# # Attention phase: ScalarE and VectorE work reordered within the key-tile slots, with the VectorE half of most filler units moved one slot later

A Trainium2 kernel in raw Bass, reviewed for correctness before it was run.

## The reference

~~~python
import numpy as np
import jax
import jax.numpy as jnp
def _softmax(x, axis=-1):
    return jax.nn.softmax(x, axis=axis)
def _gelu(x):
    return jax.nn.gelu(x, approximate=True)
def _silu(x):
    return jax.nn.silu(x)
def _sigmoid(x):
    return jax.nn.sigmoid(x)
def _layernorm(x, axis=-1, eps=1e-05):
    m = jnp.mean(x, axis=axis, keepdims=True)
    v = jnp.var(x, axis=axis, keepdims=True)
    return (x - m) / jnp.sqrt(v + eps)
def _scatter_add(tgt, idx, src, axis=0):
    return tgt.at[idx].add(src)
def _segment_sum(src, seg, n):
    return jax.ops.segment_sum(src, seg, n)
kernel_name = 'mk_cond_seq_d1_seqx_r2_43efc5'
def setup_inputs(seed: int=0):
    np.random.seed(seed)
    _w = jnp.asarray
    def _rec_inputs():
        import jax
        import jax.numpy as jnp
        _rk = jax.random.key(seed)
        x = 7.22e-05 + 1 * jax.random.normal(jax.random.fold_in(_rk, 1), (8, 512, 512), jnp.float32)
        _lenS = 512 - jax.random.randint(jax.random.fold_in(_rk, 7), (8,), 0, max(1, 512 // 4) + 1, jnp.int32)
        _lenS2 = 512 - jax.random.randint(jax.random.fold_in(_rk, 8), (8,), 0, max(1, 512 // 4) + 1, jnp.int32)
        cond_1024 = 0.0061147 + 1.02565 * jax.random.normal(jax.random.fold_in(_rk, 11), (8, 512), jnp.float32)
        return (x, cond_1024)
    x, cond_1024 = _rec_inputs()
    def _L0_cond_setup():
        import jax, jax.numpy as jnp
        import numpy as np
        D = 512
        H = 16
        HKV = 4
        HD = D // H
        REP = H // HKV
        DFF = 2048
        B, N = (4, 1024)
        EPS = 1e-05
        WSCALE = 0.02
        def _ln(x):
            m = jnp.mean(x, axis=-1, keepdims=True)
            v = jnp.mean(jnp.square(x - m), axis=-1, keepdims=True)
            return (x - m) * jax.lax.rsqrt(v + EPS)
        def _gqa_attn(h, wq, wk, wv, wo):
            b, n, d = h.shape
            q = (h @ wq.T).reshape(b, n, HKV, REP, HD)
            k = (h @ wk.T).reshape(b, n, HKV, HD)
            v = (h @ wv.T).reshape(b, n, HKV, HD)
            scores = jnp.einsum('bqgrh,bkgh->bgrqk', q, k) * (1.0 / np.sqrt(HD))
            a = jax.nn.softmax(scores, axis=-1)
            out = jnp.einsum('bgrqk,bkgh->bqgrh', a, v).reshape(b, n, d)
            return out @ wo.T
        def _mlp(h, w1, b1, w2, b2):
            h = jax.nn.gelu(h @ w1.T + b1, approximate=False)
            return h @ w2.T + b2
        key = jax.random.key(seed)
        ks = jax.random.split(key, 10)
        return {'x': jax.random.normal(ks[0], (B, N, D), jnp.float32), 'c': jax.random.normal(ks[1], (B, D), jnp.float32), 'wq': jax.random.normal(ks[2], (D, D), jnp.float32) * WSCALE, 'wk': jax.random.normal(ks[3], (HKV * HD, D), jnp.float32) * WSCALE, 'wv': jax.random.normal(ks[4], (HKV * HD, D), jnp.float32) * WSCALE, 'wo': jax.random.normal(ks[5], (D, D), jnp.float32) * WSCALE, 'w1': jax.random.normal(ks[6], (DFF, D), jnp.float32) * WSCALE, 'b1': jnp.zeros((DFF,), jnp.float32), 'w2': jax.random.normal(ks[7], (D, DFF), jnp.float32) * WSCALE, 'b2': jnp.zeros((D,), jnp.float32), 'wc': jax.random.normal(ks[8], (6 * D, D), jnp.float32) * WSCALE, 'bc': jnp.zeros((6 * D,), jnp.float32)}
    _L0_cond_all = _L0_cond_setup()
    _L0_cond_in = {k: v for k, v in _L0_cond_all.items() if k in ('wq', 'wk', 'wv', 'wo', 'w1', 'b1', 'w2', 'b2', 'wc', 'bc')}
    del _L0_cond_all
    return {'x': x, 'cond_1024': cond_1024, 'L0_cond_wq': _L0_cond_in['wq'], 'L0_cond_wk': _L0_cond_in['wk'], 'L0_cond_wv': _L0_cond_in['wv'], 'L0_cond_wo': _L0_cond_in['wo'], 'L0_cond_w1': _L0_cond_in['w1'], 'L0_cond_b1': _L0_cond_in['b1'], 'L0_cond_w2': _L0_cond_in['w2'], 'L0_cond_b2': _L0_cond_in['b2'], 'L0_cond_wc': _L0_cond_in['wc'], 'L0_cond_bc': _L0_cond_in['bc']}
def reference(x, cond_1024, L0_cond_wq, L0_cond_wk, L0_cond_wv, L0_cond_wo, L0_cond_w1, L0_cond_b1, L0_cond_w2, L0_cond_b2, L0_cond_wc, L0_cond_bc):
    import jax
    import jax.numpy as jnp
    def _L0_cond_ref(x, c, wq, wk, wv, wo, w1, b1, w2, b2, wc, bc):
        import jax, jax.numpy as jnp
        import numpy as np
        D = 512
        H = 16
        HKV = 4
        HD = D // H
        REP = H // HKV
        DFF = 2048
        B, N = (4, 1024)
        EPS = 1e-05
        WSCALE = 0.02
        def _ln(x):
            m = jnp.mean(x, axis=-1, keepdims=True)
            v = jnp.mean(jnp.square(x - m), axis=-1, keepdims=True)
            return (x - m) * jax.lax.rsqrt(v + EPS)
        def _gqa_attn(h, wq, wk, wv, wo):
            b, n, d = h.shape
            q = (h @ wq.T).reshape(b, n, HKV, REP, HD)
            k = (h @ wk.T).reshape(b, n, HKV, HD)
            v = (h @ wv.T).reshape(b, n, HKV, HD)
            scores = jnp.einsum('bqgrh,bkgh->bgrqk', q, k) * (1.0 / np.sqrt(HD))
            a = jax.nn.softmax(scores, axis=-1)
            out = jnp.einsum('bgrqk,bkgh->bqgrh', a, v).reshape(b, n, d)
            return out @ wo.T
        def _mlp(h, w1, b1, w2, b2):
            h = jax.nn.gelu(h @ w1.T + b1, approximate=False)
            return h @ w2.T + b2
        cond = jax.nn.silu(c) @ wc.T + bc
        sh1, sc1, g1, sh2, sc2, g2 = jnp.split(cond, 6, axis=-1)
        sh1, sc1, g1 = (sh1[:, None], sc1[:, None], g1[:, None])
        sh2, sc2, g2 = (sh2[:, None], sc2[:, None], g2[:, None])
        h = _ln(x) * (1.0 + sc1) + sh1
        x = x + g1 * _gqa_attn(h, wq, wk, wv, wo)
        h = _ln(x) * (1.0 + sc2) + sh2
        x = x + g2 * _mlp(h, w1, b1, w2, b2)
        return x
    x = _L0_cond_ref(x, cond_1024, L0_cond_wq, L0_cond_wk, L0_cond_wv, L0_cond_wo, L0_cond_w1, L0_cond_b1, L0_cond_w2, L0_cond_b2, L0_cond_wc, L0_cond_bc)
    return x
_drawn_inputs = setup_inputs
def setup_inputs(seed=0):
    import zlib
    import numpy as np
    out = dict(_drawn_inputs(seed))
    spreads = {'L0_cond_b1': (0.0, 0.542), 'L0_cond_b2': (0.0, 0.31), 'L0_cond_bc': (0.0, 0.1)}
    factors = {'L0_cond_wq': 8.0, 'L0_cond_wk': 8.0, 'L0_cond_wv': 2.97, 'L0_cond_wo': 3.152}
    for name, (base, spread) in spreads.items():
        noise = np.random.default_rng([zlib.crc32(name.encode()), seed]).standard_normal(out[name].shape)
        drawn = base * np.exp(spread * noise) if base else spread * noise
        out[name] = jnp.asarray(drawn.astype(out[name].dtype))
    for name, factor in factors.items():
        out[name] = (out[name] * factor).astype(out[name].dtype)
    return out
~~~

## The kernel before

This version passed the check below.

Parts that the change does not touch are left out, as marked.

~~~python
import concourse.bass as bass
from concourse import mybir
from contextlib import ExitStack
P = 128
B, N, D = 8, 512, 512
HKV, R, HD = 4, 4, 32
DFF = 2048
TT = N // P
KD = D // P
NJ = DFF // P
NC = 6 * KD
SH1, SC1, G1, SH2, SC2, G2 = (i * KD for i in range(6))
EPS = 1e-5
SCORE_SCALE = 1.0 / float(HD) ** 0.5
STACK = 3 * HD
SHIFT = STACK + 2
FILL = {(0, 0): ["VT", "Q2"], (0, 3): ["Q3"], (1, 0): ["O0"], (1, 1): ["O1"], (1, 2): ["O2"], (1, 3): ["O3", "T0", "T1"],
        (2, 0): ["T2", "T3"], (2, 1): ["K"], (2, 2): ["Q0"], (2, 3): ["Q1"], (3, 3): ["V"]}
ROWS_IN_SLOT = [6, 6, 4, 0]
FIRST_ROW = [sum(ROWS_IN_SLOT[:i]) for i in range(TT)]
TAKER = {"T": "act", "V": "act", "K": "dve", "Q": "dve", "O": "dve"}
def fill(g, kt, has_last, has_next):
    return [n for n in FILL.get((g, kt), [])
            if (has_last or n[0] != "O") and (has_next or n not in ("T0", "T1", "T2", "T3", "K", "Q0", "Q1", "V"))]
class Units:
# ... lines 26 to 54 left out
ROWS = R * TT
def row_no(b, g, i):
    return b * (HKV * (ROWS + 1)) + (g * (ROWS + 1) + i)
def layer_kernel(nc, x, cond, wq, wk, wv, wo, w1, b1, w2, b2, wc, bc, out):
    f32, f32r = mybir.dt.float32, mybir.dt.float32r
    ALU, ACT, AX = mybir.AluOpType, mybir.ActivationFunctionType, mybir.AxisListType
    x1_dram = nc.dram_tensor("x1_scratch", (B, N, D), f32, kind="Internal").ap()
    gate_dram = nc.dram_tensor("gate_scratch", (B, 2, D), f32, kind="Internal").ap()
# ... lines 63 to 66 left out
    with ExitStack() as ctx:
        def sb(stack, name, shape, dt=f32):
            return stack.enter_context(nc.sbuf_tensor(name, shape, dt))
        def ps(stack, name, shape, dt=f32):
            return stack.enter_context(nc.psum_tensor(name, shape, dt))
        def sem(name):
            return ctx.enter_context(nc.semaphore(name))
# ... lines 74 to 89 left out
def prologue(nc, f32, f32r, ALU, ACT, sb, ps, sem, ident, cond_cols, bias_cols, neg_half,
             wq_t, wk_t, wv_t, wo_t, cond, wq, wk, wv, wo, b1, wc, bc, gate_dram):
    with ExitStack() as st:
# ... lines 93 to 118 left out
        def unit_dst(u, half):
            which, kt = w_units[u]
            return w_dst[which][half][:, kt, :] if which in "qo" else w_dst[which][half][:, :, :].rearrange("p k n -> p (k n)")
        with nc.Block() as block:
            @block.sync
# ... lines 124 to 156 left out
            def _(dve):
# ... lines 158 to 174 left out
                for j in range(NC):
                    one = 1.0 if j // KD in (1, 4) else 0.0
                    nc.vector.tensor_scalar(cond_cols[:, :, j], cond_bank[:, j, :], bias_cols[:, j:j + 1], one,
                                            ALU.add, ALU.add).then_inc(cond_ready, 1)
# ... lines 179 to 182 left out
            def _(pe):
# ... lines 184 to 193 left out
                for u, (which, kt) in enumerate(w_units):
# ... lines 195 to 197 left out
                    for i in range(KD):
                        src = (attn_in[which][:, i, kt * P:kt * P + P] if which in "qo"
                               else attn_in[which][:, 0, i * P:i * P + P])
                        last = nc.tensor.transpose(w_bank[u % 2][:, i * P:i * P + P], src, ident[:, :])
                    last.then_inc(w_turned, 1)
# ... lines 203 to 225 left out
def attention(nc, f32, f32r, ALU, ACT, AX, sb, ps, sem, as_f32, seq_dram, ident, cond_cols, neg_half,
              wq_t, wk_t, wv_t, wo_t, x, x1_dram, gate_dram):
    with ExitStack() as st:
# ... lines 229 to 264 left out
        consts_ready = sem("consts_ready")
        x_loaded, stats_done, moments_done, eps_added = sem("x_loaded"), sem("stats_done"), sem("moments_done"), sem("eps_added")
        rstd_ready, shift_ready, normed, cond_copied = sem("rstd_ready"), sem("shift_ready"), sem("normed"), sem("cond_copied")
        h_hi, h_split, k_hi, q_hi = sem("h_hi"), sem("h_split"), sem("k_hi"), sem("q_hi")
# ... lines 269 to 276 left out
        STACKED = 3 * 16
# ... lines 278 to 283 left out
        def queries_stacked(b, g):
            return b * (HKV // 2 * STACKED) + (g // 2 + 1) * STACKED
        def rowed(b, g, has_next):
            if g + 1 < HKV:
                return b, g + 1
            return (b + 1, 0) if has_next else None
        def sequences(eng, before, sequence, after):
            before()
# ... lines 292 to 296 left out
        with nc.Block() as block:
            @block.sync
            def _(sp):
                def load_x(b):
                    sp.dma_start(xa[:, :, :], seq_dram(x, b)).then_inc(x_loaded, 16)
                def load_resid(b):
                    sp.dma_start(gate_now[:, :], gate_dram[bass.ds(b, 1), 0, :].partition_broadcast(P)
# ... lines 304 to 309 left out
                def stack_k(g):
                    for row, part in ((0, 0), (1, 0), (2, 1)):
                        sp.dma_start(as_f32(k_stack[HD * row:HD * row + HD, g, :]),
                                     as_f32(k_part[part][HD * g:HD * g + HD, :])).then_inc(k_stacked[g], 16)
                def stack_q(u, g, heads=range(R)):
                    if 0 in heads:
                        sp.wait_ge(proj_taken["dve"], u.taken(f"Q{g}"))
                    for r in heads:
                        for row, part in ((0, 0), (1, 1), (2, 0)):
                            sp.dma_start(as_f32(q_stack[HD * row:HD * row + HD, g, r, :]),
                                         as_f32(q_part[g % 2][part][HD * r:HD * r + HD, :])).then_inc(q_stacked[g % 2][r], 16)
                def stack_max(b, g):
                    sp.wait_ge(row_taken, row_no(b, g, ROWS) + 1)
                    for part in range(2):
                        row = as_f32(q_stack[STACK + part:STACK + part + 1, g, :, :])
                        sp.dma_start(row.rearrange("o r n -> o (r n)"), as_f32(max_row[part][:, :])).then_inc(max_stacked, 16)
                def before():
                    u = before_units()
# ... lines 328 to 360 left out
            def _(pool):
# ... lines 362 to 364 left out
                def add_probs(b, g, kt):
                    pool.wait_ge(exp_done, exps_no(b, g, kt) + R)
                    if kt > 1:
                        pool.wait_ge(added, group_no(b, g) * (TT - 1) + (kt - 1))
                    first_in = probs[0] if kt == 1 else probs_sum
                    nc.gpsimd.tensor_tensor(probs_sum[:, :, :], first_in[:, :, :], probs[kt][:, :, :],
                                            ALU.add).then_inc(added, 1)
# ... lines 372 to 399 left out
            def _(act):
# ... lines 401 to 418 left out
                def k_high(b, u, is_first=False):
                    act.wait_ge(proj_ready, u.ready("K"))
                    if not is_first:
                        act.wait_ge(k_stacked[HKV - 1], b * STACKED)
                    nc.scalar.activation(k_part[0][:, :], proj_bank[u.bank("K")][:, :], ACT.Copy).then_inc(k_hi, 1)
                def q_high(b, g, u, is_first=False):
                    act.wait_ge(proj_ready, u.ready(f"Q{g}"))
                    if not (is_first and g < 2):
                        for r in range(R):
                            act.wait_ge(q_stacked[g % 2][r], queries_stacked(b, g) - STACKED)
                    nc.scalar.activation(q_part[g % 2][0][:, :], proj_bank[u.bank(f"Q{g}")][:, :], ACT.Copy,
                                         scale=SCORE_SCALE).then_inc(q_hi, 1)
                def take_v(u):
                    act.wait_ge(proj_ready, u.ready("V"))
                    nc.scalar.activation(v_full[:, :], proj_bank[u.bank("V")][:, :], ACT.Copy).then_inc(proj_taken["act"], 1)
                def take_vt(b, u, has_last):
                    act.wait_ge(proj_ready, u.ready("VT"))
                    if has_last:
                        act.wait_ge(pv_done, tile_no(b, 0, 0))
                    nc.scalar.activation(v[:, :, :].rearrange("p t n -> p (t n)"), proj_bank[u.bank("VT")][:, :],
                                         ACT.Copy).then_inc(proj_taken["act"], 1)
                def max_high(b, g, is_first=False):
                    n = row_no(b, g, ROWS)
                    act.wait_ge(row_ready, n + 1)
                    if not is_first:
                        act.wait_ge(max_stacked, group_no(b, g) * 32)
                    nc.scalar.activation(max_row[0][:, :], row_bank[g % 2][0:ROWS, 0:P], ACT.Copy).then_inc(max_hi, 1)
                def exp(b, g, kt, r, has_last):
                    if r == 0 and (has_last or g > 0):
                        act.wait_ge(pv_done, tile_no(b, g, kt) - (TT - 1))
                        act.wait_ge(added, group_no(b, g) * (TT - 1) - (TT - 1) + max(kt, 1))
                    act.wait_ge(keys_scored, exps_no(b, g, kt) + (r + 1))
                    nc.scalar.activation(probs[kt][:, r, :], key_bank[r % 2][:, :], ACT.Exp).then_inc(exp_done, 1)
                def copy_pv(b, g, is_first=False):
                    act.wait_ge(pv_done, tile_no(b, g, TT - 1) + 1)
                    if not is_first:
                        act.wait_ge(attn_scaled, group_no(b, g))
                    nc.scalar.activation(attn_raw[:, :], pv_bank[:, :], ACT.Copy).then_inc(pv_copied, 1)
                def invert(b, g, is_first=False):
                    n = group_no(b, g)
                    act.wait_ge(sums_ready, n + 1)
                    if not is_first:
                        act.wait_ge(refined_done, n)
                    nc.scalar.activation(inverse[:, :], sum_bank[:, :], ACT.Ln).then_inc(log_done, 1)
                    act.wait_ge(log_done, n + 1)
                    nc.scalar.activation(inverse[:, :], inverse[:, :], ACT.Exp, scale=-1.0).then_inc(inverse_ready, 1)
                def attn_high(b, g):
                    act.wait_ge(attn_scaled, group_no(b, g) + 1)
                    nc.scalar.activation(attn[0][:, g, :], attn_full[:, :], ACT.Copy).then_inc(attn_hi, 1)
                def before():
                    u = before_units()
                    nc.scalar.preload_act_table_set("natural_log_exp_and_others")
                    norm(0, range(TT))
                    modulate(0, u, range(KD), is_first=True)
                    k_high(0, u, is_first=True)
                    q_high(0, 0, u, is_first=True)
                    q_high(0, 1, u, is_first=True)
                    take_v(u)
                    max_high(0, 0, is_first=True)
                def slot(b, g, kt, u, has_last, has_next):
                    prev = (b, g - 1) if g > 0 else (b - 1, HKV - 1) if has_last else None
                    first_group = (g == 1 and not has_last)
                    if kt == TT - 1 and rowed(b, g, has_next):
                        max_high(*rowed(b, g, has_next))
                    exp(b, g, kt, 0, has_last)
                    exp(b, g, kt, 1, has_last)
                    if prev and kt == 0:
                        copy_pv(*prev, is_first=first_group)
                    if prev and kt == 2:
                        invert(*prev, is_first=first_group)
                    if prev and kt == 3 and g != 1:
                        attn_high(*prev)
                    if (g, kt) == (2, 0):
                        if has_last:
                            act.wait_ge(proj_ready, u.ready("O3"))
                        attn_high(b, 0)
                    exp(b, g, kt, 2, has_last)
                    exp(b, g, kt, 3, has_last)
                    if has_next and (g, kt) in ((1, 1), (1, 2)):
                        norm(b + 1, range(2 * kt - 2, 2 * kt))
                    for name in fill(g, kt, has_last, has_next):
                        if name == "VT":
                            take_vt(b, u, has_last)
                        elif name == "V":
                            take_v(u)
                        elif name[0] == "T":
                            modulate(b + 1, u, (int(name[1]),))
                        elif name == "K":
                            k_high(b + 1, u)
                        elif name[0] == "Q":
                            q_high(b if name in ("Q2", "Q3") else b + 1, int(name[1]), u)
                def sequence(b, has_last, has_next):
                    u = seq_units(b, has_last, has_next)
                    for g in range(HKV):
                        for kt in range(TT):
                            slot(b, g, kt, u, has_last, has_next)
                def after(b):
                    copy_pv(b, HKV - 1)
                    invert(b, HKV - 1)
                    attn_high(b, HKV - 1)
                sequences(act, before, sequence, after)
            @block.vector
            def _(dve):
                def copy_cond(b):
                    nc.vector.tensor_copy(cond_now[:, :], cond_cols[:, bass.ds(b, 1), :]
                                          .rearrange("p a j -> p (a j)")).then_inc(cond_copied, 1)
                def tile_stats(tiles):
                    for tt in tiles:
                        nc.vector.bn_stats(stats[:, tt, :], xa[:, tt, :]).then_inc(stats_done, 1)
                def moments(b):
                    for tt in range(TT):
                        nc.vector.bn_aggr(mean_var[:, tt, :], stats[:, tt, :]).then_inc(moments_done, 1)
                    dve.wait_ge(moments_done, b * TT + TT)
                    nc.vector.tensor_scalar(var_eps[:, :], mean_var[:, :, 1], EPS, None, ALU.add).then_inc(eps_added, 1)
                def shift_of(b):
                    dve.wait_ge(rstd_ready, b + 1)
                    nc.vector.scalar_tensor_tensor(out=shift_col[:, :], in0=mean_var[:, :, 0], scalar=-1.0,
                                                   in1=rstd[:, :], op0=ALU.mult, op1=ALU.mult).then_inc(shift_ready, 1)
                def h_low(b, tiles):
                    for kt in tiles:
                        dve.wait_ge(h_hi, b * KD + (kt + 1))
                        nc.vector.tensor_tensor(h[1][:, kt, :], h_full[kt % 2][:, :], as_f32(h[0][:, kt, :]),
                                                ALU.subtract).then_inc(h_split, 1)
                def k_low(b, u):
                    dve.wait_ge(k_hi, b + 1)
                    nc.vector.tensor_tensor(k_part[1][:, :], proj_bank[u.bank("K")][:, :], as_f32(k_part[0][:, :]),
                                            ALU.subtract).then_inc(proj_taken["dve"], 1)
                def q_low(b, g, u):
                    dve.wait_ge(q_hi, group_no(b, g) + 1)
                    nc.vector.scalar_tensor_tensor(out=q_part[g % 2][1][:, :], in0=proj_bank[u.bank(f"Q{g}")][:, :],
                                                   scalar=SCORE_SCALE, in1=as_f32(q_part[g % 2][0][:, :]),
                                                   op0=ALU.mult, op1=ALU.subtract).then_inc(proj_taken["dve"], 1)
                def row_max(b, g, i):
                    dve.wait_ge(row_ready, row_no(b, g, i) + 1)
                    nc.vector.tensor_reduce(out=neg_max[:, g % 2, i:i + 1], in_=row_bank[(g + i) % 2][:, :], op=ALU.max,
                                            axis=AX.X, negate=True).then_inc(row_taken, 1)
                def max_low(b, g):
                    dve.wait_ge(max_hi, group_no(b, g) + 1)
                    nc.vector.tensor_tensor(max_row[1][:, :], row_bank[g % 2][0:ROWS, 0:P],
                                            as_f32(max_row[0][:, :]), ALU.subtract).then_inc(row_taken, 1)
                def refine(b, g):
                    n = group_no(b, g) + 1
                    dve.wait_ge(inverse_ready, n)
                    nc.vector.tensor_tensor(refined[:, :], sum_bank[:, :], inverse[:, :], ALU.mult).then_inc(sums_taken, 1)
                    dve.wait_ge(sums_taken, n)
                    nc.vector.scalar_tensor_tensor(out=refined[:, :], in0=refined[:, :], scalar=2.0, in1=inverse[:, :],
                                                   op0=ALU.subtract, op1=ALU.mult).then_inc(refined_done, 1)
                def divide(b, g):
                    n = group_no(b, g) + 1
                    dve.wait_ge(refined_done, n)
                    dve.wait_ge(pv_copied, n)
                    nc.vector.scalar_tensor_tensor(out=attn_full[:, :], in0=attn_raw[:, :], scalar=-1.0, in1=refined[:, :],
                                                   op0=ALU.mult, op1=ALU.mult).then_inc(attn_scaled, 1)
                def attn_low(b, g):
                    dve.wait_ge(attn_hi, group_no(b, g) + 1)
                    nc.vector.tensor_tensor(attn[1][:, g, :], attn_full[:, :], as_f32(attn[0][:, g, :]),
                                            ALU.subtract).then_inc(attn_split, 1)
                def gate(b, tt, u):
                    dve.wait_ge(proj_ready, u.ready(f"O{tt}"))
                    if tt == 0:
                        dve.wait_ge(gate_loaded, b * 16 + 16)
                    if tt >= 2:
                        dve.wait_ge(x1_added, b * TT + (tt - 1))
                    nc.vector.tensor_tensor(gated[tt % 2][:, :], proj_bank[u.bank(f"O{tt}")][:, :], gate_now[:, :],
                                            ALU.mult).then_inc(proj_taken["dve"], 1)
                def before():
                    u = before_units()
                    copy_cond(0)
                    dve.wait_ge(x_loaded, 16)
                    tile_stats(range(TT))
                    dve.wait_ge(stats_done, TT)
                    moments(0)
                    shift_of(0)
                    h_low(0, range(KD))
                    k_low(0, u)
                    q_low(0, 0, u)
                    q_low(0, 1, u)
                    for i in range(ROWS):
                        row_max(0, 0, i)
                    max_low(0, 0)
                def slot(b, g, kt, u, has_last, has_next):
                    prev = (b, g - 1) if g > 0 else (b - 1, HKV - 1) if has_last else None
                    if has_next and (g, kt) == (0, 3):
                        dve.wait_ge(stats_done, b * TT + 2 * TT)
                    if rowed(b, g, has_next):
                        for i in range(FIRST_ROW[kt], FIRST_ROW[kt] + ROWS_IN_SLOT[kt]):
                            row_max(*rowed(b, g, has_next), i)
                        if kt == TT - 1:
                            max_low(*rowed(b, g, has_next))
                    if prev and kt == 3:
                        divide(*prev)
                        if FILL.get((g, 2)) and FILL[g, 2][0][0] == "Q" and has_next:
                            q_low(b + 1, int(FILL[g, 2][0][1]), u)
                    if has_next:
                        if (g, kt) == (0, 1):
                            copy_cond(b + 1)
                            dve.wait_ge(x_loaded, b * 16 + 32)
                            tile_stats((0, 1))
                        if (g, kt) == (0, 2):
                            tile_stats((2, 3))
                        if (g, kt) == (0, 3):
                            moments(b + 1)
                        if (g, kt) == (1, 1):
                            shift_of(b + 1)
                    if prev and kt == 2:
                        refine(*prev)
                    if prev and kt == 3 and g != 1:
                        attn_low(*prev)
                    if (g, kt) == (2, 0):
                        attn_low(b, 0)
                    for name in fill(g, kt, has_last, has_next):
                        if kt == 2 and name[0] == "Q":
                            continue
                        if name[0] == "T":
                            h_low(b + 1, (int(name[1]),))
                        elif name == "K":
                            k_low(b + 1, u)
                        elif name[0] == "Q":
                            q_low(b if name in ("Q2", "Q3") else b + 1, int(name[1]), u)
                        elif name[0] == "O":
                            gate(b - 1, int(name[1]), u)
                def sequence(b, has_last, has_next):
                    u = seq_units(b, has_last, has_next)
                    for g in range(HKV):
                        for kt in range(TT):
                            slot(b, g, kt, u, has_last, has_next)
                def after(b):
                    refine(b, HKV - 1)
                    divide(b, HKV - 1)
                    attn_low(b, HKV - 1)
                    for tt in range(TT):
                        gate(b, tt, after_units())
                sequences(dve, before, sequence, after)
            @block.tensor
            def _(pe):
                def room(u, name):
                    i = u.at[name]
                    if i >= 2:
                        back = u.order[i - 2]
                        pe.wait_ge(proj_taken[TAKER[back[0]]], u.taken(back))
                    elif not (isinstance(u.base["all"], int) and u.base["all"] == 0):
                        for who in ("act", "dve"):
                            pe.wait_ge(proj_taken[who], u.base[who])
                    return proj_bank[u.bank(name)]
                def product(bank, lhs, rhs, half):
                    for kt in range(KD // 2 * half, KD // 2 * (half + 1)):
                        for i, j in ((0, 0), (0, 1), (1, 0)):
                            last = nc.tensor.matmul(bank, lhs(i, kt), rhs(j, kt), start=(kt == 0 and (i, j) == (0, 0)),
                                                    stop=(kt == KD - 1 and (i, j) == (1, 0)))
                    if half == 1:
                        last.then_inc(proj_ready, 1)
                def turn_x(b, kt, u):
                    bank = room(u, f"T{kt}")
                    for tt in range(TT):
                        if kt == 0:
                            pe.wait_ge(normed, b * TT + (tt + 1))
                        last = nc.tensor.transpose(bank[:, tt * P:tt * P + P], xa[:, tt, kt * P:kt * P + P], ident[:, :])
                    last.then_inc(proj_ready, 1)
                def turn_v(u, v_taken):
                    bank = room(u, "VT")
                    pe.wait_ge(proj_taken["act"], v_taken)
                    for tt in range(TT):
                        last = nc.tensor.transpose(bank[:, tt * P:tt * P + P], v_full[:, tt * P:tt * P + P], ident[:, :])
                    last.then_inc(proj_ready, 1)
                def project_k(b, u, half):
                    if half == 0:
                        room(u, "K")
                        pe.wait_ge(h_split, b * KD + KD)
                    product(proj_bank[u.bank("K")][:, :], lambda i, kt: wk_t[i][:, kt, :], lambda j, kt: h[j][:, kt, :], half)
                def project_q(g, u, half):
                    if half == 0:
                        room(u, f"Q{g}")
                    product(proj_bank[u.bank(f"Q{g}")][:, :], lambda i, kt: wq_t[i][:, kt, g * P:g * P + P],
                            lambda j, kt: h[j][:, kt, :], half)
                def project_v(u, half):
                    if half == 0:
                        room(u, "V")
                    product(proj_bank[u.bank("V")][:, :], lambda i, kt: wv_t[i][:, kt, :], lambda j, kt: h[j][:, kt, :], half)
                def project_out(b, tt, u, half):
                    if half == 0:
                        room(u, f"O{tt}")
                        if tt == 0:
                            pe.wait_ge(attn_split, b * HKV + HKV)
                    product(proj_bank[u.bank(f"O{tt}")][:, :], lambda i, g: attn[i][:, g, tt * P:tt * P + P],
                            lambda j, g: wo_t[j][:, g, :], half)
                def rows(b, g, i):
                    if i == 0:
                        pe.wait_ge(k_stacked[g], b * STACKED + STACKED)
                    if i % TT == 0:
                        pe.wait_ge(q_stacked[g % 2][i // TT], queries_stacked(b, g))
                    if not (isinstance(b, int) and b == 0 and g == 0 and i < 2):
                        pe.wait_ge(row_taken, row_no(b, g, i) - 1)
                    r, qt = i // TT, i % TT
# ... lines 712 to 754 left out
                def do(name, half, b, u):
                    if name == "VT":
                        turn_v(u, u.base["act"])
                    elif name[0] == "T":
                        turn_x(b + 1, int(name[1]), u)
                    elif name == "K":
                        project_k(b + 1, u, half)
                    elif name == "V":
                        project_v(u, half)
                    elif name[0] == "Q":
                        project_q(int(name[1]), u, half)
                    else:
                        project_out(b - 1, int(name[1]), u, half)
                def slot(b, g, kt, u, has_last, has_next):
                    prev = (b, g - 1) if g > 0 else (b - 1, HKV - 1) if has_last else None
                    parts = [(name, half) for name in fill(g, kt, has_last, has_next)
                             for half in ((0,) if name[0] == "T" or name == "VT" else (0, 1))]
                    cut = (len(parts) + 1) // 2
                    to_row = list(range(FIRST_ROW[kt], FIRST_ROW[kt] + ROWS_IN_SLOT[kt])) if rowed(b, g, has_next) else []
                    def some_rows(n):
                        for _ in range(min(n, len(to_row))):
                            rows(*rowed(b, g, has_next), to_row.pop(0))
                    scores(b, g, kt, 0, has_last)
                    scores(b, g, kt, 1, has_last)
                    late = (g, kt) == (3, 0)
                    some_rows(0 if late else 2 if len(to_row) > 5 else 1)
                    if kt > 0:
                        if (g, kt) == (0, 1):
                            pe.wait_ge(proj_taken["act"], u.taken("VT"))
                        values(b, g, kt - 1, is_first=not has_last and g == 0)
                    elif prev:
                        values(*prev, TT - 1)
                    some_rows(0 if late else 1)
                    scores(b, g, kt, 2, has_last)
                    scores(b, g, kt, 3, has_last)
# ... lines 790 to 793 left out
                    for name, half in parts[cut:]:
                        do(name, half, b, u)
                    if kt == 1 and prev:
                        sums(*prev, is_first=not has_last and g == 1)
                    some_rows(len(to_row))
                    if kt == TT - 2 and rowed(b, g, has_next):
                        turn_max(*rowed(b, g, has_next))
                def sequence(b, has_last, has_next):
                    u = seq_units(b, has_last, has_next)
                    for g in range(HKV):
                        for kt in range(TT):
                            slot(b, g, kt, u, has_last, has_next)
                def after(b):
                    values(b, HKV - 1, TT - 1)
# ... lines 808 to 812 left out
def mlp(nc, f32, f32r, ALU, ACT, sb, ps, sem, as_f32, seq_dram, ident, cond_cols, bias_cols, neg_half,
        w1, w2, b2, x1_dram, gate_dram, out):
    RING = 3
    with ExitStack() as st:
# ... lines 817 to 838 left out
        w_loaded = [sem(f"w_ring{i}") for i in range(RING)]
        x_loaded, stats_done, moments_done, eps_added = sem("x_loaded2"), sem("stats_done2"), sem("moments_done2"), sem("eps_added2")
        rstd_ready, shift_ready, normed, cond_copied = sem("rstd_ready2"), sem("shift_ready2"), sem("normed2"), sem("cond_copied2")
        turned, turn_free, h_ready, h_hi, h_split = sem("turned"), sem("turn_free"), sem("h_ready2"), sem("h_hi2"), sem("h_split2")
# ... lines 843 to 851 left out
        with nc.Block() as block:
            @block.sync
            def _(sp):
                def body(b, is_first, has_next):
                    if is_first:
                        sp.dma_start(xb[:, :, :], seq_dram(x1_dram, b)).then_inc(x_loaded, 16)
                        sp.dma_start(b2_rows[:, :], b2.rearrange("(a d) -> a d", a=1).partition_broadcast(P).rearrange("p a d -> p (a d)")).then_inc(b2_loaded, 16)
                        for j in range(NJ):
# ... lines 860 to 874 left out
                def load_next(b):
                    sp.wait_ge(turned, b * KD + KD)
                    sp.dma_start(xb[:, :, :], seq_dram(x1_dram, b + 1)).then_inc(x_loaded, 16)
                def store(b):
                    sp.wait_ge(y_added, b * TT + TT)
# ... lines 880 to 945 left out
            def _(dve):
                def tile_stats(b):
                    nc.vector.tensor_copy(cond_now[:, :], cond_cols[:, bass.ds(b, 1), :].rearrange("p a j -> p (a j)")).then_inc(cond_copied, 1)
                    dve.wait_ge(x_loaded, b * 16 + 16)
                    for tt in range(TT):
                        nc.vector.bn_stats(stats[:, tt, :], xb[:, tt, :]).then_inc(stats_done, 1)
                def moments(b):
                    for tt in range(TT):
                        nc.vector.bn_aggr(mean_var[:, tt, :], stats[:, tt, :]).then_inc(moments_done, 1)
                    dve.wait_ge(moments_done, b * TT + TT)
                    nc.vector.tensor_scalar(var_eps[:, :], mean_var[:, :, 1], EPS, None, ALU.add).then_inc(eps_added, 1)
                def shift_of(b):
                    dve.wait_ge(rstd_ready, b + 1)
                    nc.vector.scalar_tensor_tensor(out=shift_col[:, :], in0=mean_var[:, :, 0], scalar=-1.0,
# ... lines 960 to 974 left out
                def split_hidden(b, j, is_first):
# ... lines 976 to 979 left out
                    elif not is_first:
                        dve.wait_ge(*((down_done, b * (NJ - 1)) if j == 0 else (acc_ready, b * TT)))
                    nc.vector.tensor_copy(hidden[j % 2][0][:, :], gelu_full[j % 2][:, :]).then_inc(hid_hi, 1)
                    dve.wait_ge(hid_hi, n)
# ... lines 984 to 991 left out
                def body(b, is_first, has_next):
                    if is_first:
                        tile_stats(0)
                        dve.wait_ge(stats_done, TT)
                        moments(0)
                        shift_of(0)
                        for kt in range(KD):
                            split_h(0, kt)
                        weights_low(0)
                        dve.wait_ge(b2_loaded, 16)
                    for j in range(NJ):
                        if is_first and j + 1 < NJ:
                            weights_low(j + 1)
                        if has_next and j == 6:
                            dve.wait_ge(stats_done, b * TT + 2 * TT)
                        split_hidden(b, j, is_first)
                        if has_next and j == 5:
                            tile_stats(b + 1)
                        if has_next and j == 6:
                            moments(b + 1)
                        if has_next and j == 8:
                            shift_of(b + 1)
                    if has_next:
                        dve.wait_ge(up_ready, b * NJ + NJ)
# ... lines 1016 to 1020 left out
            def _(pe):
                PASSES = ((0, 0), (0, 1), (1, 0))
                def turn_x(b, kt, is_first=False):
# ... lines 1024 to 1026 left out
                    elif kt >= 2:
                        pe.wait_ge(h_ready, b * KD + (kt - 1))
                    else:
                        pe.wait_ge(h_ready, b * KD)
                        pe.wait_ge(w_split, 2 * NJ)
# ... lines 1032 to 1036 left out
                def turn_weights(j):
                    pe.wait_ge(w_loaded[j % RING], 32 * (j // RING) + 32)
                    if j == 0:
                        pe.wait_ge(h_ready, KD)
                    else:
                        pe.wait_ge(w_split, 2 * j - 1)
                    for kt in range(KD):
# ... lines 1044 to 1093 left out
_INS = ["x", "cond_1024", "L0_cond_wq", "L0_cond_wk", "L0_cond_wv", "L0_cond_wo", "L0_cond_w1", "L0_cond_b1",
        "L0_cond_w2", "L0_cond_b2", "L0_cond_wc", "L0_cond_bc"]
def kernel(**inputs):
# ... lines 1097 to 1102 left out
    for name in _INS:
        a = _np.ascontiguousarray(inputs[name])
        arrays[f"in_{name}_dram"] = a
        args.append(nc.dram_tensor(f"in_{name}_dram", a.shape, _mybir.dt.from_np(a.dtype), kind="ExternalInput").ap())
    out = nc.dram_tensor("out_0_dram", (B, N, D), _mybir.dt.float32, kind="ExternalOutput").ap()
# ... lines 1108 to 1111 left out
~~~

## The change

The change aims to stop VectorE from stalling at the end of a slot on filler results that TensorE and ScalarE have only just produced. Each unit's second half (`h_low`, `k_low`, `q_low`, `gate`) moves into `finish`, which runs one slot later, between the first and second pairs of row maxima. The row maxima are spread through the slot so that TensorE's two row banks keep turning over. On ScalarE, `attn_high` moves behind the last two exponentials so that the score banks are freed sooner.

~~~diff
--- before.py
+++ after.py
@@ -485,16 +485,16 @@
                     if prev and kt == 0:
                         copy_pv(*prev, is_first=first_group)
                     if prev and kt == 2:
                         invert(*prev, is_first=first_group)
-                    if prev and kt == 3 and g != 1:
-                        attn_high(*prev)
                     if (g, kt) == (2, 0):
                         if has_last:
                             act.wait_ge(proj_ready, u.ready("O3"))
                         attn_high(b, 0)
                     exp(b, g, kt, 2, has_last)
                     exp(b, g, kt, 3, has_last)
+                    if prev and kt == 3 and g != 1:
+                        attn_high(*prev)
                     if has_next and (g, kt) in ((1, 1), (1, 2)):
                         norm(b + 1, range(2 * kt - 2, 2 * kt))
                     for name in fill(g, kt, has_last, has_next):
                         if name == "VT":
@@ -595,49 +595,55 @@
                     q_low(0, 1, u)
                     for i in range(ROWS):
                         row_max(0, 0, i)
                     max_low(0, 0)
-                def slot(b, g, kt, u, has_last, has_next):
-                    prev = (b, g - 1) if g > 0 else (b - 1, HKV - 1) if has_last else None
-                    if has_next and (g, kt) == (0, 3):
-                        dve.wait_ge(stats_done, b * TT + 2 * TT)
-                    if rowed(b, g, has_next):
-                        for i in range(FIRST_ROW[kt], FIRST_ROW[kt] + ROWS_IN_SLOT[kt]):
-                            row_max(*rowed(b, g, has_next), i)
-                        if kt == TT - 1:
-                            max_low(*rowed(b, g, has_next))
-                    if prev and kt == 3:
-                        divide(*prev)
-                        if FILL.get((g, 2)) and FILL[g, 2][0][0] == "Q" and has_next:
-                            q_low(b + 1, int(FILL[g, 2][0][1]), u)
-                    if has_next:
-                        if (g, kt) == (0, 1):
-                            copy_cond(b + 1)
-                            dve.wait_ge(x_loaded, b * 16 + 32)
-                            tile_stats((0, 1))
-                        if (g, kt) == (0, 2):
-                            tile_stats((2, 3))
-                        if (g, kt) == (0, 3):
-                            moments(b + 1)
-                        if (g, kt) == (1, 1):
-                            shift_of(b + 1)
-                    if prev and kt == 2:
-                        refine(*prev)
-                    if prev and kt == 3 and g != 1:
-                        attn_low(*prev)
-                    if (g, kt) == (2, 0):
-                        attn_low(b, 0)
+                def finish(b, g, kt, u, has_last, has_next):
                     for name in fill(g, kt, has_last, has_next):
-                        if kt == 2 and name[0] == "Q":
-                            continue
                         if name[0] == "T":
                             h_low(b + 1, (int(name[1]),))
                         elif name == "K":
                             k_low(b + 1, u)
                         elif name[0] == "Q":
                             q_low(b if name in ("Q2", "Q3") else b + 1, int(name[1]), u)
                         elif name[0] == "O":
                             gate(b - 1, int(name[1]), u)
+                def norm_ahead(b, g, kt):
+                    if (g, kt) == (0, 1):
+                        copy_cond(b + 1)
+                        dve.wait_ge(x_loaded, b * 16 + 32)
+                        tile_stats((0, 1))
+                    if (g, kt) == (0, 2):
+                        tile_stats((2, 3))
+                    if (g, kt) == (0, 3):
+                        moments(b + 1)
+                    if (g, kt) == (1, 1):
+                        shift_of(b + 1)
+                def slot(b, g, kt, u, has_last, has_next):
+                    prev = (b, g - 1) if g > 0 else (b - 1, HKV - 1) if has_last else None
+                    to_row = [(*rowed(b, g, has_next), i) for i in range(FIRST_ROW[kt], FIRST_ROW[kt] + ROWS_IN_SLOT[kt])
+                              ] if rowed(b, g, has_next) else []
+                    if has_next and (g, kt) == (0, 3):
+                        dve.wait_ge(stats_done, b * TT + 2 * TT)
+                    if kt == TT - 1 and rowed(b, g, has_next):
+                        max_low(*rowed(b, g, has_next))
+                    for row in to_row[:2]:
+                        row_max(*row)
+                    if prev and kt == 3:
+                        divide(*prev)
+                    if (g, kt) != (0, 0):
+                        finish(b, *((g, kt - 1) if kt > 0 else (g - 1, TT - 1)), u, has_last, has_next)
+                    for row in to_row[2:4]:
+                        row_max(*row)
+                    if has_next:
+                        norm_ahead(b, g, kt)
+                    if prev and kt == 2:
+                        refine(*prev)
+                    if prev and kt == 3 and g != 1:
+                        attn_low(*prev)
+                    if (g, kt) == (2, 0):
+                        attn_low(b, 0)
+                    for row in to_row[4:]:
+                        row_max(*row)
                 def sequence(b, has_last, has_next):
                     u = seq_units(b, has_last, has_next)
                     for g in range(HKV):
                         for kt in range(TT):
~~~

## The check

The check is the build for the chip, then a run in the instruction-level simulator with its race detector on. The run must end, and the outputs must be finite and agree with the reference within bounds. The ways it can end:

A. it passes
B. a data race: two accesses to the same memory (SBUF, PSUM or DRAM) that nothing orders, a PSUM bank conflict among them
C. a semaphore race: a wait that different increments can meet, or an increment or clear that is not ordered with a wait and can change what the wait sees
D. deadlock or hang: instructions wait on each other for ever, whether the build finds the cycle, the simulator stops, or the run times out
E. NaN or inf turns up in an output or on the way
F. wrong values: finite, but they differ from the reference by more than the check allows
G. a read of memory that was never written or still holds another tile's data, or an access out of bounds
H. the build refuses the kernel: no space, an operand or instruction that the hardware rules do not allow, or a check of the builder such as low-precision accumulation
I. the chip stops the program with an error

## The review, before the run

The main risk is a new wait cycle. The change delays VectorE's increments of `proj_taken["dve"]`, while TensorE's program and its `room` waits stay as they were.

**Coverage of the units.** `finish` runs for the previous slot everywhere except at (0,0). The skipped predecessor is (3,3), whose only unit is `V`, taken by ScalarE. No VectorE unit is lost, and `K`, `Q` and `O` keep their relative order, so the counts behind `u.taken(...)` still match.

**Projection banks.** `room` lets unit i in when unit i-2 is taken: `back = u.order[i - 2]`. In a middle sequence the order is VT, Q2, Q3, O0, O1, O2, O3, T0, T1, T2, T3, K, Q0, Q1, V.
- O1 needs Q3, which is now taken in VectorE slot (1,0).
- O2 needs O0, taken in (1,1).
- O3 needs O1, taken in (1,2).
- T0 in slot (1,3) needs O2. VectorE takes it in its own slot (1,3), after `max_low` and `divide`. Both depend only on earlier TensorE work, so this is safe.
- T1, also in TensorE slot (1,3), needs O3. Before the change `gate` for O3 ran at the end of VectorE slot (1,3). Now it runs in VectorE slot (2,0).

**The T1 wait in detail.** VectorE slot (2,0) begins with `for row in to_row[:2]: row_max(*row)`. With `rowed(b, 2)` = (b, 3), these are rows 0 and 1 of group 3. Only after them comes `finish(b, 1, 3, ...)`, which holds `gate(b - 1, 3, u)`.

The first `row_max` waits for `row_ready` >= `row_no(b,3,0) + 1` = 68b + 52. By the end of slot (1,3) TensorE has finished 16 rows and one `turn_max` for groups 0 to 2, which gives 68b + 51. The missing increment comes from `rows(b, 3, 0)`, which TensorE issues in slot (2,0). `ROWS_IN_SLOT` gives slot kt=3 no rows at all.

TensorE cannot reach slot (2,0). It is held in slot (1,3) at `room(u, "T1")`, on `pe.wait_ge(proj_taken["dve"], u.taken("O3"))`. That increment is behind VectorE's `row_max`. TensorE waits for VectorE and VectorE waits for TensorE.

ScalarE cannot break the cycle. It runs out of work in slot (1,3), at the modulation of T1, which needs T1's transpose. SP and GpSimd do not increment either semaphore.

**When it strikes.** It needs both an `O` unit (`has_last`) and a `T` unit (`has_next`). Sequence 0 has no `O`, so there T1's `back` is Q3, taken long before. The first sequence with both is b = 1.

**Other deferrals.** K in slot (2,1) waits for `h_split`. T2 and T3's `h_low` now follow rows 6 and 7, which TensorE issues before K, so this one closes. Q1 needs K, taken in (2,2). V needs Q0, taken in (2,3). In slot (3,0) Q1's `q_low` follows rows 0 and 1 of the next sequence, and those need only K and Q0. SP's order between `stack_q` and `stack_max` is not shown, so a second cycle there is possible. It would be the same kind of failure.

**Row banks.** `rows` waits for `row_no - 1`, so row i starts after row i-2 is taken. The rows keep their order under the new splitting. `max_low` is still the seventeenth increment of each group.

**Data orderings.** `attn_high` still waits for `attn_scaled`, and `attn_low` waits for `attn_hi` before the next `divide` overwrites `attn_full`. `copy_cond` follows `h_low` of the previous modulation, which waited on `h_hi`. `moments` still comes after the `stats_done` wait. `refine` at kt 2 still precedes `divide` at kt 3. No new race is visible.

**Build, shapes and numerics.** No operand, shape, dtype or allocation changes. The values would be the same if the run ended.

The place that deserves the least trust is `finish` for slot (1,3), placed behind `to_row[:2]` of slot (2,0). The Trainium skill's "Debugging Trainium Hangs" page lists an unsatisfiable set of semaphore waits among the usual causes of a hang, and this is one.

Chances: A 3%, B 2%, C 1%, D 92%, E 0.5%, F 0.5%, G 0.5%, H 0.3%, I 0.2%.

Forecast: D.

## The result

The version deadlocked.

~~~text
DeadlockException: Deadlock detected!
simulate(): machine quiescent with 15 timeline(s) still parked — deadlock:
  core 0 I-1019: parked on SemWait { wait: SyncWait { sync_type: semaphore, id: 132, ant_name: Some("proj_taken_dve"), wait_mode: sem_ge_reg, wait_value: None, wait_reg: Some("Pool_tmp_1016") }, receive_overhead_ns: 35 }
  core 0 I-1021: parked on DeviceAcquire { device: Engine { engine: Pool, component: WAIT_STAGE }, role: OTHER, parts: DeviceParts { mask: 65535, mode: 0 } }
  core 0 I-1694: parked on SemWait { wait: SyncWait { sync_type: semaphore, id: 130, ant_name: Some("proj_ready"), wait_mode: sem_ge_reg, wait_value: None, wait_reg: Some("Activation_tmp_1691") }, receive_overhead_ns: 4 }
  core 0 I-2699: parked on SemWait { wait: SyncWait { sync_type: semaphore, id: 133, ant_name: Some("row_ready"), wait_mode: sem_ge_reg, wait_value: None, wait_reg: Some("DVE_tmp_2696") }, receive_overhead_ns: 7 }
  core 0 I-2701: parked on DeviceAcquire { device: Engine { engine: DVE, component: WAIT_STAGE }, role: OTHER, parts: DeviceParts { mask: 65535, mode: 0 } }
  core 0 I-4169: parked on DeviceAcquire { device: Engine { engine: PE, component: WAIT_STAGE }, role: OTHER, parts: DeviceParts { mask: 65535, mode: 0 } }
  core 0 I-4169: parked on SemWait { wait: SyncWait { sync_type: semaphore, id: 132, ant_name: Some("proj_taken_dve"), wait_mode: sem_ge_reg, wait_value: None, wait_reg: Some("PE_tmp_4166") }, receive_overhead_ns: 29 }
  core 0 I-4170: parked on DeviceAcquire { device: Engine { engine: PE, component: WAIT_STAGE }, role: OTHER, parts: DeviceParts { mask: 65535, mode: 0 } }
  core 0 I-4171: parked on DeviceAcquire { device: Engine { engine: PE, component: WAIT_STAGE }, role: OTHER, parts: DeviceParts { mask: 65535, mode: 0 } }
  core 0 I-4172: parked on DeviceAcquire { device: Engine { engine: PE, component: WAIT_STAGE }, role: OTHER, parts: DeviceParts { mask: 65535, mode: 0 } }
  core 0 I-7790: parked on SemWait { wait: SyncWait { sync_type: semaphore, id: 177, ant_name: Some("x1_added"), wait_mode: sem_ge_reg, wait_value: None, wait_reg: Some("SP_tmp_768") }, receive_overhead_ns: 0 }
  core 0 I-7841: parked on DeviceAcquire { device: Engine { engine: PE, component: WAIT_STAGE }, role: OTHER, parts: DeviceParts { mask: 65535, mode: 0 } }
  Core 0: PE waits for DVE, DVE waits for PE.
  The program has branches, so an instruction said to be still to come may never run.
[cut]
~~~

## The repair

A later version passed the same check. Against the failing version:

~~~diff
--- before.py
+++ after.py
@@ -8,19 +8,19 @@
 TT = N // P
 KD = D // P
 NJ = DFF // P
 NC = 6 * KD
 SH1, SC1, G1, SH2, SC2, G2 = (i * KD for i in range(6))
 EPS = 1e-5
 SCORE_SCALE = 1.0 / float(HD) ** 0.5
 STACK = 3 * HD
 SHIFT = STACK + 2
-FILL = {(0, 0): ["VT", "Q2"], (0, 3): ["Q3"], (1, 0): ["O0"], (1, 1): ["O1"], (1, 2): ["O2"], (1, 3): ["O3", "T0", "T1"],
+FILL = {(0, 0): ["VT", "Q2"], (0, 3): ["Q3"], (1, 0): ["O0"], (1, 1): ["O1"], (1, 2): ["O2"], (1, 3): ["T0", "T1", "O3"],
         (2, 0): ["T2", "T3"], (2, 1): ["K"], (2, 2): ["Q0"], (2, 3): ["Q1"], (3, 3): ["V"]}
 ROWS_IN_SLOT = [6, 6, 4, 0]
 FIRST_ROW = [sum(ROWS_IN_SLOT[:i]) for i in range(TT)]
 TAKER = {"T": "act", "V": "act", "K": "dve", "Q": "dve", "O": "dve"}
 def fill(g, kt, has_last, has_next):
     return [n for n in FILL.get((g, kt), [])
             if (has_last or n[0] != "O") and (has_next or n not in ("T0", "T1", "T2", "T3", "K", "Q0", "Q1", "V"))]
 class Units:
     def __init__(self, order, base):
~~~

## Why

**The fault.** The change runs each unit's VectorE half one slot after its own, behind that slot's first two row maxima where it has any (Q0's half already ran a slot late):

`for row in to_row[:2]:` / `row_max(*row)` … `finish(b, *((g, kt - 1) if kt > 0 else (g - 1, TT - 1)), u, has_last, has_next)`

TensorE's order and its `room` waits stayed as they were, and for one unit the two no longer fit.

**The bank wait.** `room` admits unit i when unit i-2 has been taken: `back = u.order[i - 2]`. The class `Units` is left out. If its order follows `FILL`, a sequence with both neighbours runs VT, Q2, Q3, O0, O1, O2, O3, T0, T1, T2, T3, K, Q0, Q1, V. T1 is index 8 and its `back` is O3, index 6. O3 is taken by VectorE in `gate`.

**Code order on TensorE.** Slot (1,3) issues O3, T0 and T1. `rows(b, 3, 0)` comes later, in slot (2,0), because `rowed(b, 2)` = (b, 3).

**Code order on VectorE.** Slot (1,3) now ends with the `gate` for O2. Slot (2,0) starts with rows 0 and 1 of group 3, and the `gate` for O3 comes after them.

**The cycle.** TensorE at T1 waits for `proj_taken["dve"]` to count O3, which stands behind VectorE's `row_max(b, 3, 0)`. That `row_max` waits for `row_ready` >= 68b + 52. By the end of slot (1,3) TensorE has supplied three groups of 17, that is 68b + 51. The missing increment comes from `rows(b, 3, 0)`, which stands behind T1.

Before the change, the `gate` for O3 ran in VectorE's slot (1,3), ahead of those rows, so this cycle did not exist.

**The message.** PE is parked on `proj_taken_dve`, DVE on `row_ready`, and the tool adds "PE waits for DVE, DVE waits for PE." ScalarE's wait on `proj_ready` fits the modulation of T1, whose transpose never comes. Pool on `proj_taken_dve` and SP on `x1_added` fit waiters further down the line; their code is mostly left out.

**The repair.** One line of `FILL` changes: (1,3) becomes T0, T1, O3. In the new order T0's `back` is O1, T1's is O2, O3's is T0, T2's is T1 and T3's is O3.
- VectorE takes O2 inside its slot (1,3), after `max_low` and `divide`, which need only earlier TensorE work. T1 therefore proceeds.
- The wait on O3 now belongs to T3, in TensorE's slot (2,0). There `some_rows` issues rows 0 and 1, and three more, before `parts[cut:]` reaches T3. VectorE gets its two rows, runs the `h_low` of T0 and T1 and then the `gate` for O3, and T3 is let in.
- From K onward the indices and the `back` units are unchanged.

This cures the cycle and does not hide it: no wait was dropped, and the same units are taken by the same engines. The printed repair has no other changed line. The move of `attn_high`, the split of the row maxima and the deferral itself all remain in the version that passed, so none of them is at fault alone. The fault is the deferral together with the old order of slot (1,3).

**What is not settled.** The waits hold their values in registers, so the lines shown print no counts and no sequence number. The earliest sequence with both an O and a T unit is b = 1. Register waits fit a loop body with a runtime `b`, but the exact trip is not shown.

## On a chip

It would hang on the chip too. The code has two engines waiting on semaphore increments that stand behind each other's waits, and nothing in the code shown lets either one proceed. The Trainium skill's "Debugging Trainium Hangs" page names an unsatisfiable set of semaphore waits as a kernel-level cause of hangs; a chip run itself is not run.

## The review in hindsight

The review was right, in letter and in cause. The deciding step was to write out the unit order, apply the two-bank rule to each unit, and ask in which VectorE slot the unit two places back is now taken. That gave "T1, also in TensorE slot (1,3), needs O3" against "Now it runs in VectorE slot (2,0)." The counts 68b + 52 wanted and 68b + 51 supplied then closed the loop, and `ROWS_IN_SLOT` ruled out a row in slot (1,3).

The repair bears this out: it changes only the order of O3, T0 and T1 in slot (1,3), and with it which unit T0 to T3 and O3 wait for, and the run ends.

The review also left open a second cycle around `stack_q` and `stack_max` in slot (3,0). The repaired version keeps that deferral and passes, so no such cycle stopped the run. The suspicion was marked as possible only and rested on lines left out.

## What to carry to other kernels

When a consumer's step is moved later on one engine, list every producer wait that its increment releases, and check that the step still precedes anything on its own engine that needs the producer's later work. With a two-deep bank rotation, write out the unit order and find for each unit i the place where unit i-2 is now taken. Check the slot boundaries separately: here only a unit whose taker slipped into the next slot, while its waiter stayed in the old one, closed a cycle. Reordering the units so that the wait falls after the work the other engine needs can cure it without removing any wait.
